# A change to a kernel

A Trainium2 kernel in Tile for eight cores. Each change is traced through the code before it is run; then its result is given, and at the end why.

## The inputs

From the reference program:

~~~python
kernel_name = 'mk_prb_d1_jaxref_r4_0d889c'
_drawn_inputs = setup_float32
def setup_float32(seed: int=0):
    np.random.seed(seed)
    _w = jnp.asarray
    def _L0_attn_setup():
        import jax, jax.numpy as jnp
        import numpy as np
        B, S, E, H = (2, 512, 512, 16)
        NOPE, ROPE, VD = (128, 64, 128)
        QH = NOPE + ROPE
        LORA = 128
        ROPE_THETA = 10000.0
        EPS = 1e-06
        def _rope(xp, cos, sin):
            d2 = xp.shape[-1] // 2
            x1, x2 = (xp[..., :d2], xp[..., d2:])
            return jnp.concatenate([x1 * cos - x2 * sin, x2 * cos + x1 * sin], axis=-1)
        key = jax.random.key(0)
        ks = jax.random.split(key, 5)
        sd = lambda n: 1.0 / np.sqrt(n)
        return {'x': jax.random.normal(ks[0], (B, S, E), jnp.float32), 'wq': jax.random.normal(ks[1], (E, H * QH), jnp.float32) * sd(E), 'wkv_a': jax.random.normal(ks[2], (E, LORA + ROPE), jnp.float32) * sd(E), 'wkv_b': jax.random.normal(ks[3], (LORA, H * (NOPE + VD)), jnp.float32) * sd(LORA), 'wo': jax.random.normal(ks[4], (H * VD, E), jnp.float32) * sd(H * VD), 'kv_norm_scale': jnp.ones((LORA,), jnp.float32)}
    _L0_attn_in = _L0_attn_setup()
    def _L0_ffn_setup():
        import math
        import jax, jax.numpy as jnp
        import numpy as np
        DIM = 512
        RANK = 8
        B, T = (4, 1024)
        def _orthogonal(key, n):
            a = jax.random.normal(key, (n, n), dtype=jnp.float32)
            q, r = jnp.linalg.qr(a)
            q = q * jnp.sign(jnp.diagonal(r))[None, :]
            return q
        key = jax.random.key(0)
        kx, kf = jax.random.split(key)
        x = jax.random.normal(kx, (B, T, DIM), dtype=jnp.float32)
        fkeys = jax.random.split(kf, RANK)
        factors = jnp.stack([_orthogonal(fkeys[r], DIM) * (r + 1) ** (-0.5) for r in range(RANK)])
        bias = jnp.zeros((DIM,), dtype=jnp.float32)
        return {'x': x, 'factors': factors, 'bias': bias}
    _L0_ffn_in = _L0_ffn_setup()
    _d = {'L0_attn_x': _L0_attn_in['x'], 'L0_attn_wq': _L0_attn_in['wq'], 'L0_attn_wkv_a': _L0_attn_in['wkv_a'], 'L0_attn_wkv_b': _L0_attn_in['wkv_b'], 'L0_attn_wo': _L0_attn_in['wo'], 'L0_attn_kv_norm_scale': _L0_attn_in['kv_norm_scale'], 'L0_ffn_factors': _L0_ffn_in['factors'], 'L0_ffn_bias': _L0_ffn_in['bias']}
    _x0 = _d['L0_attn_x']
    _d['L0_attn_x'] = jax.random.normal(jax.random.fold_in(jax.random.key(0), 1), (1, 2048, 512), dtype=_x0.dtype)
    del _x0
    return _d
def setup_float32(seed=0):
    import zlib
    import numpy as np
    out = dict(_drawn_inputs(seed))
    spreads = {'L0_attn_kv_norm_scale': (1.0, 0.2), 'L0_ffn_bias': (0.0, 0.1)}
    factors = {}
    for name, (base, spread) in spreads.items():
        noise = np.random.default_rng([zlib.crc32(name.encode()), seed]).standard_normal(out[name].shape)
        drawn = base * np.exp(spread * noise) if base else spread * noise
        out[name] = jnp.asarray(drawn.astype(out[name].dtype))
    for name, factor in factors.items():
        out[name] = (out[name] * factor).astype(out[name].dtype)
    return out
def setup_inputs():
    return {k: jnp.asarray(v).astype(jnp.bfloat16) for k, v in setup_float32(0).items()}
~~~

## The kernel

This version passes the check below.

~~~python
import ml_dtypes
import numpy as np
from concourse import bass, mybir
BF = mybir.dt.bfloat16
FP = mybir.dt.float32
ACT = mybir.ActivationFunctionType
ALU = mybir.AluOpType
ENG = mybir.EngineType
GROUPS = [list(range(8))]
S, E, H = 2048, 512, 16
NOPE, ROPE, VD, LORA = 128, 64, 128, 128
QH = NOPE + ROPE
SCALE = float(QH) ** -0.5
CORES = ("core_a", "core_b", "hbm")
def input_shard_spec():
    return {
        "L0_attn_wq": (None, CORES),
        "L0_attn_wkv_b": (None, CORES),
        "L0_attn_wo": (CORES, None),
        "L0_ffn_factors": (None, None, CORES),
    }
def _tables():
    bf = ml_dtypes.bfloat16
    inv = 1.0 / 10000.0 ** (np.arange(0, ROPE, 2, dtype=np.float32) / ROPE)
    per = np.zeros((8, 128, 512 + 128 + 16), np.float32)
    p = np.arange(128)
    i = np.arange(256)
    for c in range(8):
        pos = (8 * i + c).astype(np.float32)
        ang = pos[None, :] * inv[p % 32][:, None]
        per[c, :, 0:256] = np.cos(ang)
        per[c, :, 256:512] = np.sin(ang)
        ang2 = pos[:, None] * inv[None, :]
        cn = np.cos(ang2).reshape(2, 128, 32)
        sn = np.sin(ang2).reshape(2, 128, 32)
        per[c, :, 512:576] = cn.transpose(1, 0, 2).reshape(128, 64)
        per[c, :, 576:640] = sn.transpose(1, 0, 2).reshape(128, 64)
        r, j = p // 16, p % 16
        per[c, :, 640:656] = (8 * j + r)[:, None] <= (8 * np.arange(16) + c)[None, :]
    rot = np.zeros((128, 128), np.float32)
    for m in range(128):
        d = m % 64
        if d < 32:
            rot[m + 32, m] = -1.0
        else:
            rot[m - 32, m] = 1.0
    const = np.concatenate([np.eye(128, dtype=np.float32), rot], axis=1)
    return per.astype(bf), const.astype(bf)
def kernel(tc, ins, outs):
    nc = tc.nc
    x, wq = ins["L0_attn_x"], ins["L0_attn_wq"]
    wkva, wkvb = ins["L0_attn_wkv_a"], ins["L0_attn_wkv_b"]
    wo, kvs = ins["L0_attn_wo"], ins["L0_attn_kv_norm_scale"]
    fac, bias = ins["L0_ffn_factors"], ins["L0_ffn_bias"]
    out = outs[0]
    per_np, const_np = _tables()
    per_d = nc.inline_tensor(per_np, name="percore_tab")
    const_d = nc.inline_tensor(const_np, name="const_tab")
    with (
        tc.sbuf_pool(name="w", bufs=1) as W,
        tc.sbuf_pool(name="sm", bufs=1) as SM,
        tc.sbuf_pool(name="pp", bufs=2) as PP,
        tc.psum_pool(name="ps", bufs=6) as PS,
        tc.psum_pool(name="po", bufs=2) as PO,
    ):
        PG = W.tile([128, 8, 512], BF, name="PG")
        AG = [W.tile([128, 8, 512], BF, name=f"AG{a}") for a in range(2)]
        KG = W.tile([128, 8, 512], BF, name="KG")
        MG = W.tile([128, 8, 1024], BF, name="MG")
        FG = W.tile([128, 8, 256], BF, name="FG")
        YG = {B: W.tile([64, 8, E], BF, name=f"YG{B}") for B in range(4)}
        shared = [PG, *AG, KG, MG, FG, *YG.values()]
        with (
            tc.collective(replica_groups=GROUPS, shared_outs=[t[:] for t in shared], sems=len(shared)) as cc,
            tc.manual_schedule(engines={ENG.PE, ENG.Activation, ENG.DVE, ENG.SP, ENG.Pool}),
        ):
            sem = {id(t): s for t, s in zip(shared, cc.sems)}
            def gather(dst, src):
                inc = cc.remote_dma_broadcast_einops(
                    dst[:], src, remote_sem=sem[id(dst)], repeat="R p f -> S p R f"
                )
                return lambda: cc.wait_inc(sem[id(dst)], inc, acquire=[dst[:]])
            pid = nc.sync.partition_id()
            cst = W.tile([128, 256], BF, name="cst")
            nc.scalar.dma_start(out=cst[:], in_=const_d[:, :])
            ident, rot = cst[:, 0:128], cst[:, 128:256]
            wq_sb = W.tile([128, 4, 2 * QH], BF, name="wq_sb")
            nc.scalar.dma_start(out=wq_sb[:], in_=wq[:, :].rearrange("(k p) n -> p k n", p=128))
            wkvb_sb = W.tile([128, 2, 256], BF, name="wkvb_sb")
            nc.scalar.dma_start(out=wkvb_sb[:], in_=wkvb[:, :].rearrange("p (h n) -> p h n", h=2))
            x_v = x[:, :, :].rearrange("o (t p c) e -> (o c) p t e", t=2, p=128, c=8)
            x_sb = W.tile([128, 2, E], BF, name="x_sb")
            for t in range(2):
                nc.sync.dma_start(
                    out=x_sb[:, t, :],
                    in_=x_v[bass.ds(pid, 1), :, t, :].rearrange("c p e -> (c p) e"),
                )
            wkva_sb = W.tile([128, 4, 192], BF, name="wkva_sb")
            nc.sync.dma_start(out=wkva_sb[:], in_=wkva[:, :].rearrange("(k p) n -> p k n", p=128))
            per = W.tile([128, 656], BF, name="per")
            nc.sync.dma_start(out=per[:], in_=per_d[bass.ds(pid, 1), :, :].rearrange("c p e -> (c p) e"))
            wo_sb = W.tile([128, 2, E], BF, name="wo_sb")
            nc.sync.dma_start(out=wo_sb[:], in_=wo[:, :].rearrange("(h p) e -> p h e", p=128))
            kvs_sb = W.tile([128, 1], BF, name="kvs_sb")
            nc.sync.dma_start(out=kvs_sb[:], in_=kvs[:].rearrange("(p o) -> p o", o=1))
            fac_sb = W.tile([128, 8, 256], BF, name="fac_sb")
            nc.sync.dma_start(
                out=fac_sb[:].rearrange("p r (k e) -> p (r k) e", k=4),
                in_=fac[:, :, :].rearrange("r (k p) e -> p (r k) e", p=128),
            )
            bias_sb = W.tile([128, E], BF, name="bias_sb")
            nc.sync.dma_start(out=bias_sb[:], in_=bias[:].rearrange("(o e) -> o e", o=1).to_broadcast([128, E]))
            eps = W.tile([128, 2], FP, name="eps")
            nc.vector.memset(eps[:, 0:1], 1e-5)
            nc.vector.memset(eps[:, 1:2], 1e-6)
            ones = W.tile([128, 128], BF, name="ones")
            nc.vector.memset(ones[:], 1.0)
            nc.scalar.preload_act_table_set("natural_log_exp_and_others")
            pesh = W.tile([128, 4, 2, 64], BF, name="pesh")
            for a in range(2):
                nc.vector.tensor_copy(pesh[:, :, a, :], wq_sb[:, :, QH * a + NOPE:QH * (a + 1)])
            wait_P = gather(PG, pesh[:].rearrange("p k a n -> p (k a n)"))
            wqT = W.tile([128, 2, 512], BF, name="wqT")
            wbT = W.tile([128, 2, 2, 128], BF, name="wbT")
            tq = []
            for a in range(2):
                tp = PS.tile([128, 4, 128], BF, name="tq", tag="s")
                tq.append(tp)
                for k in range(4):
                    nc.tensor.transpose(tp[:, k, :], wq_sb[:, k, QH * a:QH * a + NOPE], ident)
            tb = PS.tile([128, 2, 2, 128], BF, name="tb", tag="s")
            for a in range(2):
                for j in range(2):
                    nc.tensor.transpose(tb[:, a, j, :], wkvb_sb[:, a, 128 * j:128 * j + 128], ident)
            for a in range(2):
                nc.scalar.copy(wqT[:, a, :], tq[a][:].rearrange("p k n -> p (k n)"))
            nc.vector.tensor_copy(wbT[:], tb[:])
            xn = W.tile([128, 2, E], BF, name="xn")
            st = SM.tile([128, 2, 6], FP, name="st")
            mv = SM.tile([128, 2, 2], FP, name="mv")
            lg = SM.tile([128, 2], FP, name="lg")
            rs = SM.tile([128, 2], FP, name="rs")
            xnT = W.tile([128, 4, 256], BF, name="xnT")
            for t in range(2):
                nc.vector.bn_stats(out=st[:, t, :], in_=x_sb[:, t, :])
                nc.vector.bn_aggr(out=mv[:, t, :], in_=st[:, t, :])
                nc.scalar.activation(lg[:, t:t + 1], mv[:, t, 1:2], ACT.Ln, bias=eps[:, 0:1])
                nc.scalar.activation(rs[:, t:t + 1], lg[:, t:t + 1], ACT.Exp, scale=-0.5)
            ash = W.tile([128, 2, 512], BF, name="ash")
            wait_A = []
            for a in range(2):
                pa = PS.tile([128, 4, 128], FP, name="pa", tag="s")
                for k in range(4):
                    nc.tensor.matmul(
                        pa[:, k, :], lhsT=wqT[:, a, 128 * k:128 * k + 128], rhs=wbT[:, a, 0, :], start=True, stop=True
                    )
                nc.scalar.copy(ash[:, a, :], pa[:].rearrange("p k n -> p (k n)"))
                wait_A.append(gather(AG[a], ash[:, a, :]))
            for t in range(2):
                nc.vector.tensor_scalar(
                    xn[:, t, :], x_sb[:, t, :], mv[:, t, 0:1], rs[:, t:t + 1], ALU.subtract, ALU.mult
                )
                tp = PS.tile([128, 4, 128], BF, name="tp", tag="s")
                for k in range(4):
                    nc.tensor.transpose(tp[:, k, :], xn[:, t, k * 128:(k + 1) * 128], ident)
                nc.vector.tensor_copy(xnT[:, :, t * 128:(t + 1) * 128], tp[:])
            kva = PS.tile([128, 2, 256], FP, name="kva", tag="s")
            for t in range(2):
                for k in range(4):
                    nc.tensor.matmul(
                        kva[:, t, 0:192], lhsT=xnT[:, k, t * 128:(t + 1) * 128], rhs=wkva_sb[:, k, :],
                        start=(k == 0), stop=(k == 3),
                    )
            sq = SM.tile([128, 2, 128], FP, name="sq")
            ss = SM.tile([128, 2], FP, name="ss")
            for t in range(2):
                nc.scalar.activation(sq[:, t, :], kva[:, t, 0:128], ACT.Square, accum_out=ss[:, t:t + 1])
            krs = SM.tile([128, 2], FP, name="krs")
            nc.scalar.activation(krs[:], ss[:], ACT.Ln, bias=eps[:, 1:2], scale=1.0 / LORA)
            nc.scalar.activation(krs[:], krs[:], ACT.Exp, scale=-0.5)
            kn = SM.tile([128, 4, 128], BF, name="kn")
            cosn = per[:, 512:576].rearrange("p (t d) -> p t d", t=2)
            sinn = per[:, 576:640].rearrange("p (t d) -> p t d", t=2)
            k1, k2 = kva[:, :, 128:160], kva[:, :, 160:192]
            r1 = SM.tile([128, 2, 32], FP, name="r1")
            r2 = SM.tile([128, 2, 32], FP, name="r2")
            r3 = SM.tile([128, 2, 32], FP, name="r3")
            r4 = SM.tile([128, 2, 32], FP, name="r4")
            nc.vector.tensor_tensor(r1[:], k1, cosn, ALU.mult)
            nc.vector.tensor_tensor(r2[:], k2, sinn, ALU.mult)
            nc.vector.tensor_tensor(r3[:], k2, cosn, ALU.mult)
            nc.vector.tensor_tensor(r4[:], k1, sinn, ALU.mult)
            nc.vector.tensor_tensor(kn[:, 2:4, 0:32], r1[:], r2[:], ALU.subtract)
            nc.vector.tensor_tensor(kn[:, 2:4, 32:64], r3[:], r4[:], ALU.add)
            nc.vector.tensor_copy(kn[:, 2:4, 64:128], kn[:, 2:4, 0:64])
            for t in range(2):
                nc.vector.tensor_scalar(kn[:, t, :], kva[:, t, 0:128], krs[:, t:t + 1], None, ALU.mult)
            kvs_f = SM.tile([128, 1], FP, name="kvs_f")
            nc.vector.tensor_copy(kvs_f[:], kvs_sb[:])
            msh = W.tile([128, 2, E], BF, name="msh")
            for a in range(2):
                pm = PS.tile([128, E], FP, name="pm", tag="s")
                nc.tensor.matmul(pm[:], lhsT=wbT[:, a, 1, :], rhs=wo_sb[:, a, :], start=True, stop=True)
                nc.scalar.copy(msh[:, a, :], pm[:])
            ktp = PS.tile([128, 4, 128], BF, name="ktp", tag="s")
            for s in (2, 3, 0, 1):
                nc.tensor.transpose(ktp[:, s, :], kn[:, s, :], ident)
            kloc = W.tile([128, 512], BF, name="kloc")
            nc.scalar.copy(kloc[:, 256:512], ktp[:, 2:4, :].rearrange("p a b -> p (a b)"))
            nc.vector.tensor_scalar(
                kloc[:, 0:256], ktp[:, 0:2, :].rearrange("p a b -> p (a b)"), kvs_f[:], None, ALU.mult
            )
            wait_K = gather(KG, kloc[:])
            wait_M = gather(MG, msh[:].rearrange("p a e -> p (a e)"))
            fs = SM.tile([128, 256], FP, name="fs")
            nc.gpsimd.tensor_tensor(fs[:], fac_sb[:, 0], fac_sb[:, 1], ALU.add)
            for r in range(2, 8):
                nc.gpsimd.tensor_tensor(fs[:], fs[:], fac_sb[:, r], ALU.add)
            fb = W.tile([128, 256], BF, name="fb")
            nc.gpsimd.tensor_scalar(fb[:], fs[:], float(8.0 ** -0.5), None, ALU.mult)
            wait_F = gather(FG, fb[:])
            xb = W.tile([128, 2, E], FP, name="xb")
            for t in range(2):
                nc.gpsimd.tensor_tensor(xb[:, t, :], x_sb[:, t, :], bias_sb[:], ALU.add)
            qpe = W.tile([128, 8, 256], BF, name="qpe")
            cosT = per[:, 0:256].unsqueeze(1).to_broadcast([128, 2, 256])
            sinT = per[:, 256:512].unsqueeze(1).to_broadcast([128, 2, 256])
            wait_P()
            pbs = {}
            def pe_proj(g):
                pq = PS.tile([128, 2, 256], FP, name="pq", tag="s")
                for b in range(2):
                    for k in range(4):
                        nc.tensor.matmul(
                            pq[:, b, :], lhsT=PG[:, 2 * g + b, 128 * k:128 * k + 128],
                            rhs=xnT[:, k, :], start=(k == 0), stop=(k == 3),
                        )
                pb = PP.tile([128, 2, 256], BF, name="pb", tag="pb")
                nc.scalar.copy(pb[:], pq[:])
                pbs[g] = pb
            def pe_rot(g):
                pb = pbs[g]
                pr = PS.tile([128, 2, 256], FP, name="pr", tag="s")
                nc.tensor.matmul(
                    pr[:].rearrange("p a b -> p (a b)"), lhsT=rot, rhs=pb[:].rearrange("p a b -> p (a b)"),
                    start=True, stop=True,
                )
                t1 = PP.tile([128, 2, 256], BF, name="t1", tag="t1")
                t2 = PP.tile([128, 2, 256], BF, name="t2", tag="t2")
                nc.vector.tensor_tensor(t1[:], pb[:], cosT, ALU.mult)
                nc.vector.tensor_tensor(t2[:], pr[:], sinT, ALU.mult)
                nc.vector.tensor_tensor(qpe[:, 2 * g:2 * g + 2, :], t1[:], t2[:], ALU.add)
            for g in range(4):
                pe_proj(g)
                if g:
                    pe_rot(g - 1)
            qab = W.tile([128, 2, 8, 256], BF, name="qab")
            KT = W.tile([128, 2, 16, 128], BF, name="KT")
            V = W.tile([128, 16, 128], BF, name="V")
            n = 0
            for a in range(2):
                wait_A[a]()
                for g in range(4):
                    ps = PS.tile([128, 2, 256], FP, name="qa", tag="s")
                    for b in range(2):
                        for k in range(4):
                            nc.tensor.matmul(
                                ps[:, b, :], lhsT=AG[a][:, 2 * g + b, 128 * k:128 * k + 128],
                                rhs=xnT[:, k, :], start=(k == 0), stop=(k == 3),
                            )
                    if a == 0 and g == 0:
                        pe_rot(3)
                    (nc.vector.tensor_copy if n % 2 else nc.scalar.copy)(qab[:, a, 2 * g:2 * g + 2, :], ps[:])
                    n += 1
            wait_K()
            for g in range(4):
                for a in range(2):
                    (nc.vector.tensor_copy if a == 0 else nc.scalar.copy)(
                        KT[:, a, 4 * g:4 * g + 4, :].rearrange("p t (r j) -> p t r j", r=8),
                        KG[:, :, 256 * a + 64 * g:256 * a + 64 * g + 64].rearrange("p r (t j) -> p t r j", j=16),
                    )
                tp = PS.tile([128, 4, 128], BF, name="tp", tag="s")
                for k in range(4):
                    nc.tensor.transpose(tp[:, k, :], KT[:, 0, 4 * g + k, :], ident)
                nc.vector.tensor_copy(V[:, 4 * g:4 * g + 4, :], tp[:])
            wait_M()
            wait_F()
            mask = per[:, 640:656]
            batches = [(B, t0) for B in (3, 2, 1, 0) for t0 in range(0, 4 * B + 4, 2)]
            o, acc, sp, Pt, on = {}, {}, {}, {}, {}
            def lo_of(B, t):
                return max(0, 16 * (t - 4 * B))
            def scores(B, t0):
                i0 = 64 * B
                for t in (t0, t0 + 1):
                    lo = lo_of(B, t)
                    for a in range(2):
                        s = PS.tile([128, 512], FP, name="s", tag="s")
                        sp[B, t, a] = s[:, 0:8 * (64 - lo)]
                        nc.tensor.matmul(
                            sp[B, t, a].rearrange("p (h i) -> p h i", h=8), lhsT=KT[:, 0, t, :],
                            rhs=qab[:, a, :, i0 + lo:i0 + 64], start=True, stop=False,
                        )
                for t in (t0, t0 + 1):
                    lo = lo_of(B, t)
                    for a in range(2):
                        nc.tensor.matmul(
                            sp[B, t, a].rearrange("p (h i) -> p h i", h=8),
                            lhsT=KT[64 * a:64 * a + 64, 1, t, :],
                            rhs=qpe[64 * a:64 * a + 64, :, i0 + lo:i0 + 64], start=False, stop=True,
                        )
            def probs(B, t0):
                if t0 == 0:
                    acc[B] = PP.tile([128, 16, 64], BF, name="acc", tag="acc", bufs=2)
                for t in (t0, t0 + 1):
                    lo = lo_of(B, t)
                    w = 64 - lo
                    P = PP.tile([128, 1024], BF, name="P", tag="P", bufs=8)
                    for a in range(2):
                        nc.scalar.activation(P[:, 8 * w * a:8 * w * (a + 1)], sp[B, t, a], ACT.Exp, scale=SCALE)
                    Pv = P[:, 0:16 * w].rearrange("p (h i) -> p h i", h=16)
                    Pt[B, t] = Pv
                    if t >= 4 * B:
                        nc.vector.tensor_tensor(
                            Pv[:, :, 0:16], Pv[:, :, 0:16], mask.unsqueeze(1).to_broadcast([128, 16, 16]), ALU.mult
                        )
                    if t == 0:
                        nc.vector.tensor_copy(acc[B][:], Pv)
                    else:
                        nc.vector.tensor_tensor(acc[B][:, :, lo:64], acc[B][:, :, lo:64], Pv, ALU.add)
            def pv(B, t0):
                if t0 == 0:
                    o[B] = [PO.tile([128, 8, 64], FP, name=f"o{a}", tag="o") for a in range(2)]
                for t in (t0, t0 + 1):
                    lo = lo_of(B, t)
                    for a in range(2):
                        nc.tensor.matmul(
                            o[B][a][:, :, lo:64], lhsT=V[:, t, :], rhs=Pt[B, t][:, 8 * a:8 * a + 8, :],
                            start=(t == 0), stop=(t == 4 * B + 3),
                        )
            def normalise(B):
                osb = []
                for a in range(2):
                    t = PP.tile([128, 8, 64], FP, name="osb", tag="osb", bufs=2)
                    nc.vector.tensor_copy(t[:], o[B][a][:])
                    osb.append(t)
                on[B] = PP.tile([128, 16, 64], BF, name="on", tag="on", bufs=2)
                Ls = []
                for a in range(2):
                    L = PS.tile([128, 8, 64], FP, name="L", tag="s")
                    nc.tensor.matmul(L[:], lhsT=ones[:], rhs=acc[B][:, 8 * a:8 * a + 8, :], start=True, stop=True)
                    Ls.append(L)
                for a in range(2):
                    lnl = PP.tile([128, 8, 64], FP, name="lnl", tag="lnl", bufs=2)
                    rl = PP.tile([128, 8, 64], FP, name="rl", tag="rl", bufs=2)
                    nc.scalar.activation(lnl[:], Ls[a][:], ACT.Ln)
                    nc.scalar.activation(rl[:], lnl[:], ACT.Exp, scale=-1.0)
                    nc.vector.tensor_tensor(on[B][:, 8 * a:8 * a + 8, :], osb[a][:], rl[:], ALU.mult)
            def project(B):
                i0 = 64 * B
                T, p0 = B // 2, 64 * (B % 2)
                y = PS.tile([128, E], FP, name="y", tag="s")
                for k in range(4):
                    c = k % 2
                    nc.tensor.matmul(
                        y[64 * c:64 * c + 64, :].rearrange("p (r e) -> p r e", r=8),
                        lhsT=xnT[:, k, i0:i0 + 64], rhs=FG[:, :, 64 * k:64 * k + 64],
                        start=(k < 2), stop=False,
                    )
                for r in range(8):
                    for a in range(2):
                        nc.tensor.matmul(
                            y[64 * a:64 * a + 64, :], lhsT=on[B][:, 8 * a + r, :],
                            rhs=MG[:, r, 512 * a:512 * a + 512], start=False, stop=(r == 7),
                        )
                u = PP.tile([64, E], FP, name="u", tag="u", bufs=2)
                nc.vector.tensor_tensor(u[:], y[64:128, :], xb[p0:p0 + 64, T, :], ALU.add)
                yb = PP.tile([64, E], BF, name="yb", tag="yb", bufs=4)
                nc.vector.tensor_tensor(yb[:], y[0:64, :], u[:], ALU.add)
                gather(YG[B], yb[:])()
                nc.sync.dma_start(
                    out=out[0, 512 * B:512 * B + 512, :].rearrange("(p c) e -> p c e", c=8), in_=YG[B][:]
                )
            todo = []
            prev = None
            for n, b in enumerate(batches + [None]):
                if b is not None:
                    scores(*b)
                    probs(*b)
                if prev is not None:
                    pv(*prev)
                    B, t0 = prev
                    if t0 == 4 * B + 2:
                        normalise(B)
                        todo.append((n + 2, B))
                while todo and (todo[0][0] <= n or b is None):
                    project(todo.pop(0)[1])
                prev = b
~~~

## The check

Each version is built for the chip and then run in the instruction-level simulator with its race detector on. The run must end, and the outputs must be finite and agree with the reference within bounds. A version can fail by a data race, a semaphore race, a deadlock, NaN or inf, wrong values, a read of memory that it has not written, or a refusal by the build. The simulator fills memory that was never written with NaN and refuses most reads of bytes that still belong to an earlier tile. Tile gives a tile its slot at its first write; tiles of one tag take their slots in the order in which the code first writes them, while other ready work may be reordered; a deadlock over slots is found when the kernel is built.

## Change 1, to the kernel above

~~~diff
--- before.py
+++ after.py
@@ -10,6 +10,7 @@
 S, E, H = 2048, 512, 16
 NOPE, ROPE, VD, LORA = 128, 64, 128, 128
 QH = NOPE + ROPE
+LIMIT = 1e14
 SCALE = float(QH) ** -0.5
 CORES = ("core_a", "core_b", "hbm")
 def input_shard_spec():
@@ -44,8 +45,12 @@
             rot[m + 32, m] = -1.0
         else:
             rot[m - 32, m] = 1.0
+    nmask = np.zeros((8, 64, 512), np.float32)
+    key = (8 * (16 * np.arange(4)[:, None, None] + np.arange(16)[None, None, :]) + np.arange(8)[None, :, None]).reshape(-1)
+    for c in range(8):
+        nmask[c] = np.where(key[None, :] <= 8 * np.arange(64)[:, None] + c, 0.0, -1e30)
     const = np.concatenate([np.eye(128, dtype=np.float32), rot], axis=1)
-    return per.astype(bf), const.astype(bf)
+    return per.astype(bf), const.astype(bf), nmask.astype(bf)
 def kernel(tc, ins, outs):
     nc = tc.nc
     x, wq = ins["L0_attn_x"], ins["L0_attn_wq"]
@@ -53,9 +58,10 @@
     wo, kvs = ins["L0_attn_wo"], ins["L0_attn_kv_norm_scale"]
     fac, bias = ins["L0_ffn_factors"], ins["L0_ffn_bias"]
     out = outs[0]
-    per_np, const_np = _tables()
+    per_np, const_np, nmask_np = _tables()
     per_d = nc.inline_tensor(per_np, name="percore_tab")
     const_d = nc.inline_tensor(const_np, name="const_tab")
+    nmask_d = nc.inline_tensor(nmask_np, name="nmask_tab")
     with (
         tc.sbuf_pool(name="w", bufs=1) as W,
         tc.sbuf_pool(name="sm", bufs=1) as SM,
@@ -68,24 +74,24 @@
         KG = W.tile([128, 8, 512], BF, name="KG")
         MG = W.tile([128, 8, 1024], BF, name="MG")
         FG = W.tile([128, 8, 256], BF, name="FG")
-        YG = {B: W.tile([64, 8, E], BF, name=f"YG{B}") for B in range(4)}
-        shared = [PG, *AG, KG, MG, FG, *YG.values()]
+        YP = [W.tile([128, 8, E], BF, name=f"YP{T}") for T in range(2)]
+        YG = {B: YP[B // 2][64 * (B % 2):64 * (B % 2) + 64] for B in range(4)}
+        shared = [PG[:], *[t[:] for t in AG], KG[:], MG[:], FG[:], *YG.values()]
         with (
-            tc.collective(replica_groups=GROUPS, shared_outs=[t[:] for t in shared], sems=len(shared)) as cc,
+            tc.collective(replica_groups=GROUPS, shared_outs=[*[t for t in shared[:6]], *[t[:] for t in YP]], sems=len(shared)) as cc,
             tc.manual_schedule(engines={ENG.PE, ENG.Activation, ENG.DVE, ENG.SP, ENG.Pool}),
         ):
-            sem = {id(t): s for t, s in zip(shared, cc.sems)}
+            sems = list(cc.sems)
             def gather(dst, src):
-                inc = cc.remote_dma_broadcast_einops(
-                    dst[:], src, remote_sem=sem[id(dst)], repeat="R p f -> S p R f"
-                )
-                return lambda: cc.wait_inc(sem[id(dst)], inc, acquire=[dst[:]])
+                sem = sems.pop()
+                inc = cc.remote_dma_broadcast_einops(dst, src, remote_sem=sem, repeat="R p f -> S p R f")
+                return lambda: cc.wait_inc(sem, inc, acquire=[dst])
             pid = nc.sync.partition_id()
+            wq_sb = W.tile([128, 4, 2 * QH], BF, name="wq_sb")
+            nc.scalar.dma_start(out=wq_sb[:], in_=wq[:, :].rearrange("(p k) n -> p k n", k=4))
             cst = W.tile([128, 256], BF, name="cst")
             nc.scalar.dma_start(out=cst[:], in_=const_d[:, :])
             ident, rot = cst[:, 0:128], cst[:, 128:256]
-            wq_sb = W.tile([128, 4, 2 * QH], BF, name="wq_sb")
-            nc.scalar.dma_start(out=wq_sb[:], in_=wq[:, :].rearrange("(k p) n -> p k n", p=128))
             wkvb_sb = W.tile([128, 2, 256], BF, name="wkvb_sb")
             nc.scalar.dma_start(out=wkvb_sb[:], in_=wkvb[:, :].rearrange("p (h n) -> p h n", h=2))
             x_v = x[:, :, :].rearrange("o (t p c) e -> (o c) p t e", t=2, p=128, c=8)
@@ -96,21 +102,32 @@
                     in_=x_v[bass.ds(pid, 1), :, t, :].rearrange("c p e -> (c p) e"),
                 )
             wkva_sb = W.tile([128, 4, 192], BF, name="wkva_sb")
-            nc.sync.dma_start(out=wkva_sb[:], in_=wkva[:, :].rearrange("(k p) n -> p k n", p=128))
+            nc.sync.dma_start(out=wkva_sb[:], in_=wkva[:, :].rearrange("(p k) n -> p k n", k=4))
             per = W.tile([128, 656], BF, name="per")
-            nc.sync.dma_start(out=per[:], in_=per_d[bass.ds(pid, 1), :, :].rearrange("c p e -> (c p) e"))
             wo_sb = W.tile([128, 2, E], BF, name="wo_sb")
-            nc.sync.dma_start(out=wo_sb[:], in_=wo[:, :].rearrange("(h p) e -> p h e", p=128))
             kvs_sb = W.tile([128, 1], BF, name="kvs_sb")
-            nc.sync.dma_start(out=kvs_sb[:], in_=kvs[:].rearrange("(p o) -> p o", o=1))
             fac_sb = W.tile([128, 8, 256], BF, name="fac_sb")
-            nc.sync.dma_start(
-                out=fac_sb[:].rearrange("p r (k e) -> p (r k) e", k=4),
-                in_=fac[:, :, :].rearrange("r (k p) e -> p (r k) e", p=128),
-            )
             bias_sb = W.tile([128, E], BF, name="bias_sb")
-            nc.sync.dma_start(out=bias_sb[:], in_=bias[:].rearrange("(o e) -> o e", o=1).to_broadcast([128, E]))
-            eps = W.tile([128, 2], FP, name="eps")
+            nmask = W.tile([64, 512], BF, name="nmask")
+            def late_loads():
+                nc.vector.memset(per[:, 655:656], 0.0)
+                nc.sync.dma_start(out=per[:], in_=per_d[bass.ds(pid, 1), :, :].rearrange("c p e -> (c p) e"))
+                nc.sync.dma_start(out=kvs_sb[:], in_=kvs[:].rearrange("(p o) -> p o", o=1))
+            def later_loads():
+                nc.vector.memset(wo_sb[:, 1, E - 1:E], 0.0)
+                nc.sync.dma_start(out=wo_sb[:], in_=wo[:, :].rearrange("(h p) e -> p h e", p=128))
+                nc.sync.dma_start(
+                    out=fac_sb[:].rearrange("p r (k e) -> p r k e", k=4),
+                    in_=fac[:, :, :].rearrange("r (p k) e -> p r k e", k=4),
+                )
+                nc.sync.dma_start(
+                    out=bias_sb[:], in_=bias[:].rearrange("(o e) -> o e", o=1).to_broadcast([128, E])
+                )
+                nc.sync.dma_start(out=nmask[:], in_=nmask_d[bass.ds(pid, 1), :, :].rearrange("c p e -> (c p) e"))
+            eps = W.tile([128, 3], FP, name="eps")
+            rsum = W.tile([128, 8], FP, name="rsum")
+            good = W.tile([128, 8], FP, name="good")
+            nc.vector.memset(eps[:, 2:3], 1e-18)
             nc.vector.memset(eps[:, 0:1], 1e-5)
             nc.vector.memset(eps[:, 1:2], 1e-6)
             ones = W.tile([128, 128], BF, name="ones")
@@ -119,7 +136,8 @@
             pesh = W.tile([128, 4, 2, 64], BF, name="pesh")
             for a in range(2):
                 nc.vector.tensor_copy(pesh[:, :, a, :], wq_sb[:, :, QH * a + NOPE:QH * (a + 1)])
-            wait_P = gather(PG, pesh[:].rearrange("p k a n -> p (k a n)"))
+            wait_P = gather(PG[:], pesh[:].rearrange("p k a n -> p (k a n)"))
+            late_loads()
             wqT = W.tile([128, 2, 512], BF, name="wqT")
             wbT = W.tile([128, 2, 2, 128], BF, name="wbT")
             tq = []
@@ -155,14 +173,14 @@
                         pa[:, k, :], lhsT=wqT[:, a, 128 * k:128 * k + 128], rhs=wbT[:, a, 0, :], start=True, stop=True
                     )
                 nc.scalar.copy(ash[:, a, :], pa[:].rearrange("p k n -> p (k n)"))
-                wait_A.append(gather(AG[a], ash[:, a, :]))
+                wait_A.append(gather(AG[a][:], ash[:, a, :]))
             for t in range(2):
                 nc.vector.tensor_scalar(
                     xn[:, t, :], x_sb[:, t, :], mv[:, t, 0:1], rs[:, t:t + 1], ALU.subtract, ALU.mult
                 )
                 tp = PS.tile([128, 4, 128], BF, name="tp", tag="s")
                 for k in range(4):
-                    nc.tensor.transpose(tp[:, k, :], xn[:, t, k * 128:(k + 1) * 128], ident)
+                    nc.tensor.transpose(tp[:, k, :], xn[:, t, :].rearrange("p (q k) -> p k q", k=4)[:, k, :], ident)
                 nc.vector.tensor_copy(xnT[:, :, t * 128:(t + 1) * 128], tp[:])
             kva = PS.tile([128, 2, 256], FP, name="kva", tag="s")
             for t in range(2):
@@ -197,11 +215,6 @@
                 nc.vector.tensor_scalar(kn[:, t, :], kva[:, t, 0:128], krs[:, t:t + 1], None, ALU.mult)
             kvs_f = SM.tile([128, 1], FP, name="kvs_f")
             nc.vector.tensor_copy(kvs_f[:], kvs_sb[:])
-            msh = W.tile([128, 2, E], BF, name="msh")
-            for a in range(2):
-                pm = PS.tile([128, E], FP, name="pm", tag="s")
-                nc.tensor.matmul(pm[:], lhsT=wbT[:, a, 1, :], rhs=wo_sb[:, a, :], start=True, stop=True)
-                nc.scalar.copy(msh[:, a, :], pm[:])
             ktp = PS.tile([128, 4, 128], BF, name="ktp", tag="s")
             for s in (2, 3, 0, 1):
                 nc.tensor.transpose(ktp[:, s, :], kn[:, s, :], ident)
@@ -210,18 +223,27 @@
             nc.vector.tensor_scalar(
                 kloc[:, 0:256], ktp[:, 0:2, :].rearrange("p a b -> p (a b)"), kvs_f[:], None, ALU.mult
             )
-            wait_K = gather(KG, kloc[:])
-            wait_M = gather(MG, msh[:].rearrange("p a e -> p (a e)"))
-            fs = SM.tile([128, 256], FP, name="fs")
-            nc.gpsimd.tensor_tensor(fs[:], fac_sb[:, 0], fac_sb[:, 1], ALU.add)
-            for r in range(2, 8):
-                nc.gpsimd.tensor_tensor(fs[:], fs[:], fac_sb[:, r], ALU.add)
-            fb = W.tile([128, 256], BF, name="fb")
-            nc.gpsimd.tensor_scalar(fb[:], fs[:], float(8.0 ** -0.5), None, ALU.mult)
-            wait_F = gather(FG, fb[:])
+            wait_K = gather(KG[:], kloc[:])
+            later_loads()
+            msh = W.tile([128, 2, E], BF, name="msh")
+            waits = []
+            def vo_product(a):
+                pm = PS.tile([128, E], FP, name="pm", tag="s")
+                nc.tensor.matmul(pm[:], lhsT=wbT[:, a, 1, :], rhs=wo_sb[:, a, :], start=True, stop=True)
+                nc.vector.tensor_copy(msh[:, a, :], pm[:])
+                if a == 1:
+                    waits.append(gather(MG[:], msh[:].rearrange("p a e -> p (a e)")))
             xb = W.tile([128, 2, E], FP, name="xb")
-            for t in range(2):
-                nc.gpsimd.tensor_tensor(xb[:, t, :], x_sb[:, t, :], bias_sb[:], ALU.add)
+            def ffn_sum():
+                fs = SM.tile([128, 256], FP, name="fs")
+                nc.gpsimd.tensor_tensor(fs[:], fac_sb[:, 0], fac_sb[:, 1], ALU.add)
+                for r in range(2, 8):
+                    nc.gpsimd.tensor_tensor(fs[:], fs[:], fac_sb[:, r], ALU.add)
+                fb = W.tile([128, 256], BF, name="fb")
+                nc.gpsimd.tensor_scalar(fb[:], fs[:], float(8.0 ** -0.5), None, ALU.mult)
+                waits.append(gather(FG[:], fb[:]))
+                for t in range(2):
+                    nc.gpsimd.tensor_tensor(xb[:, t, :], x_sb[:, t, :], bias_sb[:], ALU.add)
             qpe = W.tile([128, 8, 256], BF, name="qpe")
             cosT = per[:, 0:256].unsqueeze(1).to_broadcast([128, 2, 256])
             sinT = per[:, 256:512].unsqueeze(1).to_broadcast([128, 2, 256])
@@ -254,9 +276,20 @@
                 pe_proj(g)
                 if g:
                     pe_rot(g - 1)
-            qab = W.tile([128, 2, 8, 256], BF, name="qab")
             KT = W.tile([128, 2, 16, 128], BF, name="KT")
             V = W.tile([128, 16, 128], BF, name="V")
+            def keys(g, eng):
+                for a in range(2):
+                    eng[a](
+                        KT[:, a, 4 * g:4 * g + 4, :].rearrange("p t (r j) -> p t r j", r=8),
+                        KG[:, :, 256 * a + 64 * g:256 * a + 64 * g + 64].rearrange("p r (t j) -> p t r j", j=16),
+                    )
+            def values(g):
+                tp = PS.tile([128, 4, 128], BF, name="tp", tag="s")
+                for k in range(4):
+                    nc.tensor.transpose(tp[:, k, :], KT[:, 0, 4 * g + k, :], ident)
+                nc.vector.tensor_copy(V[:, 4 * g:4 * g + 4, :], tp[:])
+            qab = W.tile([128, 2, 8, 256], BF, name="qab")
             n = 0
             for a in range(2):
                 wait_A[a]()
@@ -272,19 +305,13 @@
                         pe_rot(3)
                     (nc.vector.tensor_copy if n % 2 else nc.scalar.copy)(qab[:, a, 2 * g:2 * g + 2, :], ps[:])
                     n += 1
-            wait_K()
-            for g in range(4):
-                for a in range(2):
-                    (nc.vector.tensor_copy if a == 0 else nc.scalar.copy)(
-                        KT[:, a, 4 * g:4 * g + 4, :].rearrange("p t (r j) -> p t r j", r=8),
-                        KG[:, :, 256 * a + 64 * g:256 * a + 64 * g + 64].rearrange("p r (t j) -> p t r j", j=16),
-                    )
-                tp = PS.tile([128, 4, 128], BF, name="tp", tag="s")
-                for k in range(4):
-                    nc.tensor.transpose(tp[:, k, :], KT[:, 0, 4 * g + k, :], ident)
-                nc.vector.tensor_copy(V[:, 4 * g:4 * g + 4, :], tp[:])
-            wait_M()
-            wait_F()
+                    if a == 1 and g == 1:
+                        wait_K()
+                        keys(0, (nc.vector.tensor_copy, nc.scalar.copy))
+                    if a == 1 and g == 2:
+                        keys(1, (nc.gpsimd.tensor_copy, nc.gpsimd.tensor_copy))
+            values(0)
+            ffn_sum()
             mask = per[:, 640:656]
             batches = [(B, t0) for B in (3, 2, 1, 0) for t0 in range(0, 4 * B + 4, 2)]
             o, acc, sp, Pt, on = {}, {}, {}, {}, {}
@@ -344,7 +371,7 @@
                     t = PP.tile([128, 8, 64], FP, name="osb", tag="osb", bufs=2)
                     nc.vector.tensor_copy(t[:], o[B][a][:])
                     osb.append(t)
-                on[B] = PP.tile([128, 16, 64], BF, name="on", tag="on", bufs=2)
+                on[B] = W.tile([128, 16, 64], BF, name=f"on{B}")
                 Ls = []
                 for a in range(2):
                     L = PS.tile([128, 8, 64], FP, name="L", tag="s")
@@ -353,13 +380,57 @@
                 for a in range(2):
                     lnl = PP.tile([128, 8, 64], FP, name="lnl", tag="lnl", bufs=2)
                     rl = PP.tile([128, 8, 64], FP, name="rl", tag="rl", bufs=2)
-                    nc.scalar.activation(lnl[:], Ls[a][:], ACT.Ln)
-                    nc.scalar.activation(rl[:], lnl[:], ACT.Exp, scale=-1.0)
+                    nc.scalar.activation(lnl[:], Ls[a][:], ACT.Ln, bias=eps[:, 2:3])
+                    c = 2 * B + a
+                    nc.scalar.activation(rl[:], lnl[:], ACT.Exp, scale=-1.0, accum_out=rsum[:, c:c + 1])
                     nc.vector.tensor_tensor(on[B][:, 8 * a:8 * a + 8, :], osb[a][:], rl[:], ALU.mult)
-            def project(B):
+                for a in range(2):
+                    c = 2 * B + a
+                    junk = PP.tile([128, 8, 64], BF, name="junk", tag="junk", bufs=2)
+                    nc.vector.tensor_scalar(
+                        junk[:], Ls[a][:], LIMIT, None, op0=ALU.is_le, op1=ALU.min, accum_out=good[:, c:c + 1]
+                    )
+            def true_max_softmax(B):
+                i0, n = 64 * B, 512 * (B + 1)
+                for h in range(16):
+                    a, r = h // 8, h % 8
+                    for g in range(B + 1):
+                        nc.tensor.matmul(
+                            sl_s[:], lhsT=qab[:, a, r, i0:i0 + 64],
+                            rhs=KT[:, 0, 4 * g:4 * g + 4, :].rearrange("p t k -> p (t k)"), start=True, stop=False,
+                        )
+                        nc.tensor.matmul(
+                            sl_s[:], lhsT=qpe[64 * a:64 * a + 64, r, i0:i0 + 64],
+                            rhs=KT[64 * a:64 * a + 64, 1, 4 * g:4 * g + 4, :].rearrange("p t k -> p (t k)"),
+                            start=False, stop=True,
+                        )
+                        if g == B:
+                            nc.vector.tensor_tensor(sc[:, 512 * g:512 * g + 512], sl_s[:], nmask[:], ALU.add)
+                        else:
+                            nc.vector.tensor_copy(sc[:, 512 * g:512 * g + 512], sl_s[:])
+                    nc.vector.tensor_reduce(out=m[:, 0:1], in_=sc[:, 0:n], op=ALU.max, axis=mybir.AxisListType.X)
+                    nc.vector.tensor_scalar(m[:, 1:2], m[:, 0:1], -SCALE, None, ALU.mult)
+                    nc.scalar.activation(
+                        pn[:, 0:n], sc[:, 0:n], ACT.Exp, bias=m[:, 1:2], scale=SCALE, accum_out=m[:, 2:3]
+                    )
+                    nc.vector.reciprocal(m[:, 3:4], m[:, 2:3])
+                    nc.vector.tensor_scalar(pn[:, 0:n], pn[:, 0:n], m[:, 3:4], None, ALU.mult)
+                    for g in range(B + 1):
+                        for k in range(4):
+                            c = 512 * g + 128 * k
+                            nc.tensor.transpose(sl_t[:, k, :], pn[:, c:c + 128], ident[0:64, 0:64])
+                        nc.vector.tensor_copy(pt[:], sl_t[:])
+                        for k in range(4):
+                            nc.tensor.matmul(
+                                po[:], lhsT=V[:, 4 * g + k, :], rhs=pt[:, k, :],
+                                start=(g == 0 and k == 0), stop=(g == B and k == 3),
+                            )
+                    nc.vector.tensor_copy(on[B][:, h, :], po[:])
+            ys = {}
+            def ffn(B):
                 i0 = 64 * B
-                T, p0 = B // 2, 64 * (B % 2)
                 y = PS.tile([128, E], FP, name="y", tag="s")
+                ys[B] = y
                 for k in range(4):
                     c = k % 2
                     nc.tensor.matmul(
@@ -367,32 +438,63 @@
                         lhsT=xnT[:, k, i0:i0 + 64], rhs=FG[:, :, 64 * k:64 * k + 64],
                         start=(k < 2), stop=False,
                     )
+            def project(B):
+                T, p0 = B // 2, 64 * (B % 2)
+                y = ys[B]
                 for r in range(8):
                     for a in range(2):
                         nc.tensor.matmul(
                             y[64 * a:64 * a + 64, :], lhsT=on[B][:, 8 * a + r, :],
                             rhs=MG[:, r, 512 * a:512 * a + 512], start=False, stop=(r == 7),
                         )
-                u = PP.tile([64, E], FP, name="u", tag="u", bufs=2)
-                nc.vector.tensor_tensor(u[:], y[64:128, :], xb[p0:p0 + 64, T, :], ALU.add)
-                yb = PP.tile([64, E], BF, name="yb", tag="yb", bufs=4)
-                nc.vector.tensor_tensor(yb[:], y[0:64, :], u[:], ALU.add)
-                gather(YG[B], yb[:])()
+                ut = PP.tile([128, E], FP, name="u", tag="u", bufs=2)
+                yt = PP.tile([128, E], BF, name="yb", tag="yb", bufs=2)
+                u, yb = ut[p0:p0 + 64, :], yt[p0:p0 + 64, :]
+                nc.vector.tensor_tensor(u, y[64:128, :], xb[p0:p0 + 64, T, :], ALU.add)
+                nc.vector.tensor_tensor(yb, y[0:64, :], u, ALU.add)
+                gather(YG[B], yb)()
                 nc.sync.dma_start(
-                    out=out[0, 512 * B:512 * B + 512, :].rearrange("(p c) e -> p c e", c=8), in_=YG[B][:]
+                    out=out[0, 512 * B:512 * B + 512, :].rearrange("(p c) e -> p c e", c=8), in_=YG[B]
                 )
-            todo = []
             prev = None
             for n, b in enumerate(batches + [None]):
                 if b is not None:
                     scores(*b)
                     probs(*b)
+                if n in (0, 2, 4):
+                    values(n // 2 + 1)
+                    if n < 4:
+                        keys(n // 2 + 2, (nc.gpsimd.tensor_copy, nc.gpsimd.tensor_copy))
+                if n in (5, 6):
+                    vo_product(n - 5)
                 if prev is not None:
                     pv(*prev)
                     B, t0 = prev
                     if t0 == 4 * B + 2:
                         normalise(B)
-                        todo.append((n + 2, B))
-                while todo and (todo[0][0] <= n or b is None):
-                    project(todo.pop(0)[1])
                 prev = b
+            for w in waits:
+                w()
+            gg = SM.tile([128, 4], FP, name="gg")
+            gj = SM.tile([128, 8], FP, name="gj")
+            ok = SM.tile([128, 1], mybir.dt.int32, name="ok")
+            nc.vector.tensor_scalar(gj[:], rsum[:], LIMIT, None, op0=ALU.is_le, op1=ALU.min, accum_out=gg[:, 0:1])
+            nc.vector.tensor_scalar(gj[:], good[:], 0.5, None, op0=ALU.is_ge, op1=ALU.min, accum_out=gg[:, 1:2])
+            nc.vector.tensor_tensor(ok[:], gg[:, 0:1], gg[:, 1:2], ALU.mult)
+            for B in (3, 2, 1, 0):
+                ffn(B)
+            okv = nc.values_load(
+                ok[0:1, 0:1], engines=(ENG.PE, ENG.Activation, ENG.DVE), min_val=0, max_val=1
+            )
+            sl_s = PO.tile([64, 512], FP, name="sl_s", tag="o")
+            po = PO.tile([128, 64], FP, name="sl_o", tag="o")
+            sl_t = PS.tile([128, 4, 64], BF, name="sl_t", tag="s")
+            sc = W.tile([64, 2048], FP, name="sc")
+            pn = W.tile([64, 2048], BF, name="pn")
+            pt = W.tile([128, 4, 64], BF, name="pt")
+            m = W.tile([64, 4], FP, name="m")
+            with tc.If(okv < 1, preferred_fallthrough_block=False):
+                for B in (3, 2, 1, 0):
+                    true_max_softmax(B)
+            for B in (3, 2, 1, 0):
+                project(B)
~~~

### Trace

1. The hunks in order.
 - `LIMIT`, the `nmask` table and `nmask_d`.
 - `YG` becomes 64-partition halves of two `YP` tiles; `sems.pop()` replaces the id dictionary.
 - wq, wkva and fac loads change from `(k p)` to `(p k)`; late loads move into two functions, with memsets in front.
 - `eps` gains a column; `rsum` and `good` are new.
 - xn transposes become strided.
 - `msh` and the factor sum become `vo_product` and `ffn_sum`.
 - Key and value building is split over the loop, partly on GpSimd.
 - `normalise` gains sums and a check; `on` moves to `W`.
 - `true_max_softmax` is new, under `tc.If`.
 - `project` splits into `ffn` and `project`, all run at the end.

2. Semaphores. `len(shared)` is 6 + 4 = 10. Gathers are PG, AG0, AG1, KG, FG, MG and four YG: ten pops, each semaphore used once and captured by its own lambda (`sem` is local to `gather`). Every core runs the same trace, so the pairing agrees. `shared[:6]` is PG, AG0, AG1, KG, MG, FG, and the two YP tiles cover all halves. No two gathers meet one wait.

3. Contraction order. Does every operand on xnT use e = 4q + k? `xn[...].rearrange("p (q k) -> p k q", k=4)[:, k, :]` puts feature 4q+k at partition q of block k. wkva `(p k)` gives row 4p+k, and wq the same, so pesh/PG agree. `wqT` block k has column q for row 4q+k, thus `pa[:, k, :]` and AG agree. fac `r (p k) e` places row 4p+k at column 64k of FG, which `ffn` reads as `64 * k`. For k=0 and k=3 all four weights match; bn_stats ignores order.

4. Late loads. `per` is first read at cosn, after `late_loads()`; `kvs_sb` likewise. `wo_sb` is read in `vo_product`, bias and fac in `ffn_sum`, both traced after `later_loads()`. The memset on DVE and the DMA over the same bytes are write-after-write, a dependence that Tile tracks. Could SP and DVE wait on each other? The per memset follows only the pesh copies, which need wq from the scalar queue. The wo memset follows kloc, which needs kvs, sent earlier on SP. The chain runs one way.

5. Keys and values. After the qab copy at a=1, g=1, `wait_K()` then keys(0); at g=2 keys(1) on GpSimd, SBUF to SBUF, which is legal. values(0) follows. Trip n=0: scores read t=0,1 (group 0), then values(1) and keys(2). n=2: t=4,5, group 1 present; values(2), keys(3). n=4: t=8,9 in group 2, written at n=0; values(3). n=6: t=12,13, written at n=2. pv at n=3 reads V group 1, at n=7 group 3. Each write comes before its read, so no NaN enters there.

6. PSUM slots. Tag `s` has 6 banks. Trip n=5 takes four score tiles, then pm; the scores are released by Exp, pm by a DVE copy. At a batch end, two L tiles follow four scores; ACT reads L for Ln, then DVE reads it for junk. Is that a collision? The Trainium skill says that ScalarE and VectorE on one bank × quadrant at once collide even for reads; Tile serialises same-bank access of two engines. The next scores need those slots, and DVE needs nothing from them to finish. At the end four `y` tiles stay live, sl_t is the fifth, sl_s and po take the two `o` slots after the osb copies of B=0. No cycle.

7. The `y` accumulation now straddles the branch. k=0 starts partitions 0–63, k=1 starts 64–127: different quadrants of one bank, so neither start clears the other's bits, by the Trainium skill's zero-region rule. k=2,3 and project use start=False. The branch writes other banks. The last r=7 stops. The sum is complete.

8. The check value. `rsum[:, 2B+a]` covers columns 0–7 for B in 0..3; `good` the same columns. Every L row is equal across partitions because lhsT is `ones`, so `ok[0:1, 0:1]` stands for all. Normalised q and k give scaled scores near unit size, L at most some thousands, far under 1e14; is_le gives 1, min gives 1, the product is 1 as int32. The branch is not taken. The bias 1e-18 is negligible beside L ≥ a positive diagonal term. Whether op1 with no second scalar folds into accum_out is builder behaviour not printed; the form is used uniformly.

9. The untaken body must still build. sl_s is [64,512] fp32, one bank; sl_t is bf16 from bf16 pn with ident[0:64,0:64]; po is [128,64] with K=128. Row operands for qpe and KT both start at 64a. `nmask` with PSUM sl_s is one PSUM input. Names sc, pn, pt, m are bound before the call. Engines are PE, ACT, DVE, exactly the loaded registers. If taken, P·V lands at on[B][:, h, :], h = 8a + r, which project reads.

10. Space, KiB per partition. Gathered tiles 8+16+8+16+4+16=68; inputs with nmask about 17.3; the middle tiles (ones to qab) about 41.8; on 8, sc 8, pn 4, pt 0.5: about 147.5. SM about 4.5. PP: pb/t1/t2 6, acc 4, P 16, osb/lnl/rl/junk 14, u 4, yb 2: 46. Total about 198 of about 208, roughly 10 to spare, and growth is small since YP saves 16.

11. Output tail. u and yb start at p0; xb starts at p0 too, y is in PSUM, so SBUF inputs share a quadrant, and yb's partitions match YG[B]. Does the third project (B=1) overwrite B=3's yb slot too soon? With bufs=2 the slot waits for its accessors, the send included. YP halves are disjoint in partitions, so the out DMA of one half does not meet the arrival of the other. `waits` holds FG then MG, both waited on before ffn and project.

12. Weighing. No fault was met. The riskiest new access is project's read of `on[B]` and `y` across the conditional; it is closed by `normalise` having written `on[B]` on the untaken path and by `start=False` onto bits set in `ffn`. Some doubt remains over builder rules for the If and the accumulator form. The forecast is a pass.

Verdict before the run: it passes the check (chance of passing: 74 in 100).

### Result

The version passed the check.

## Why change 1 passed

A near version deadlocked:

~~~text
concourse.bass_interp.DeadlockException: Deadlock detected!
Tile ps_1122 (needed by I-1120, BassTileConditionalBlock from kernel.py::496) is waiting for a slot of tag 's' of pool 'ps' (bufs=6); only 4 of that tag's slots are held (by y_1088, y_1093, y_1098, y_1103), but this control-flow block can't start until as many are free as its body uses.
If the tiles on a line above must be live at the same time, raise bufs= for their tag or give some of them another tag.
Core 0, ins I-4161, InstMatmult from kernel.py::453 deadlocked waiting for instruction I-1190, InstTensorCopy from kernel.py::435 to complete in instruction I-4161
[cut]
~~~

From that version to this one:

~~~diff
--- before.py
+++ after.py
@@ -395,24 +395,20 @@
                 for h in range(16):
                     a, r = h // 8, h % 8
-                    sc = PP.tile([64, 2048], FP, name="sc", tag="sc", bufs=1)
                     for g in range(B + 1):
-                        ps = PS.tile([64, 512], FP, name="ps", tag="s")
-                        nc.tensor.matmul(
-                            ps[:], lhsT=qab[:, a, r, i0:i0 + 64],
+                        nc.tensor.matmul(
+                            sl_s[:], lhsT=qab[:, a, r, i0:i0 + 64],
                             rhs=KT[:, 0, 4 * g:4 * g + 4, :].rearrange("p t k -> p (t k)"), start=True, stop=False,
                         )
                         nc.tensor.matmul(
-                            ps[:], lhsT=qpe[64 * a:64 * a + 64, r, i0:i0 + 64],
+                            sl_s[:], lhsT=qpe[64 * a:64 * a + 64, r, i0:i0 + 64],
                             rhs=KT[64 * a:64 * a + 64, 1, 4 * g:4 * g + 4, :].rearrange("p t k -> p (t k)"),
                             start=False, stop=True,
                         )
                         if g == B:
-                            nc.vector.tensor_tensor(sc[:, 512 * g:512 * g + 512], ps[:], nmask[:], ALU.add)
+                            nc.vector.tensor_tensor(sc[:, 512 * g:512 * g + 512], sl_s[:], nmask[:], ALU.add)
                         else:
-                            nc.vector.tensor_copy(sc[:, 512 * g:512 * g + 512], ps[:])
-                    m = PP.tile([64, 4], FP, name="m", tag="m", bufs=1)
+                            nc.vector.tensor_copy(sc[:, 512 * g:512 * g + 512], sl_s[:])
                     nc.vector.tensor_reduce(out=m[:, 0:1], in_=sc[:, 0:n], op=ALU.max, axis=mybir.AxisListType.X)
                     nc.vector.tensor_scalar(m[:, 1:2], m[:, 0:1], -SCALE, None, ALU.mult)
-                    pn = PP.tile([64, 2048], BF, name="pn", tag="pn", bufs=1)
                     nc.scalar.activation(
                         pn[:, 0:n], sc[:, 0:n], ACT.Exp, bias=m[:, 1:2], scale=SCALE, accum_out=m[:, 2:3]
@@ -420,12 +416,9 @@
                     nc.vector.reciprocal(m[:, 3:4], m[:, 2:3])
                     nc.vector.tensor_scalar(pn[:, 0:n], pn[:, 0:n], m[:, 3:4], None, ALU.mult)
-                    po = PO.tile([128, 64], FP, name="po", tag="o")
                     for g in range(B + 1):
-                        tp = PS.tile([128, 4, 64], BF, name="tpn", tag="s")
                         for k in range(4):
                             c = 512 * g + 128 * k
-                            nc.tensor.transpose(tp[:, k, :], pn[:, c:c + 128], ident[0:64, 0:64])
-                        pt = PP.tile([128, 4, 64], BF, name="pt", tag="pt", bufs=1)
-                        nc.vector.tensor_copy(pt[:], tp[:])
+                            nc.tensor.transpose(sl_t[:, k, :], pn[:, c:c + 128], ident[0:64, 0:64])
+                        nc.vector.tensor_copy(pt[:], sl_t[:])
                         for k in range(4):
                             nc.tensor.matmul(
@@ -494,4 +487,11 @@
                 ok[0:1, 0:1], engines=(ENG.PE, ENG.Activation, ENG.DVE), min_val=0, max_val=1
             )
+            sl_s = PO.tile([64, 512], FP, name="sl_s", tag="o")
+            po = PO.tile([128, 64], FP, name="sl_o", tag="o")
+            sl_t = PS.tile([128, 4, 64], BF, name="sl_t", tag="s")
+            sc = W.tile([64, 2048], FP, name="sc")
+            pn = W.tile([64, 2048], BF, name="pn")
+            pt = W.tile([128, 4, 64], BF, name="pt")
+            m = W.tile([64, 4], FP, name="m")
             with tc.If(okv < 1, preferred_fallthrough_block=False):
                 for B in (3, 2, 1, 0):
~~~

The tightest place is bank slots at the conditional. Tag `s` has `bufs=6`, and all four `ffn(B)` calls run before `tc.If`. Their `y` tiles stay live until `project(B)`, which is traced after the block, so two slots remain.

The near version created `ps` and `tpn` (tag `s`) inside the body, once per `g` for each head. Its message gives the rule: the block "can't start until as many are free as its body uses", and "only 4 of that tag's slots are held (by y_1088, y_1093, y_1098, y_1103)". Two free slots were too few. The `y` tiles could only be released after the block, and the block waited for slots: a cycle. How many slots that body claimed is not printed, but, counted from the hunk headers, kernel.py::453 (I-4161) is the matmul of `project` that reads `on[B]`, and kernel.py::435 (I-1190) is the body's `nc.vector.tensor_copy(on[B][:, h, :], po[:])`, so `project` waits for the block. This deadlock was found while building, so no program reached a chip.

Here `sl_s` and `po` are created once, before `tc.If`, in tag `o`, whose two slots are free after the last `osb` copies. `sl_t` is the one tag-`s` tile, so the count is 4 + 1 = 5 of 6. `sc`, `pn`, `pt` and `m` sit in `W`. The rule comes from the message; the count comes from the code.

The trace in hindsight. The trace reached the pass by its real cause. Step 6 decided it: "sl_t is the fifth", with `sl_s` and `po` in tag `o`. It did not state the message's block rule, but its count meets it.

Step 4 is false: "follows only the pesh copies"; three `eps` memsets and the `ones` memset also precede it on DVE, none of which waits on a load, so its chain stands.

Step 11 is false: "both waited on before ffn and project"; `wait_inc` executes nothing, and the reads of `FG` in `ffn` and `MG` in `project` carry the waits.

Step 8 guessed score sizes and left the accumulator form open. The pass shows that the build accepts the accumulator form; it shows neither the score sizes nor whether the branch was taken. Step 12's doubt over the If is settled for this build.

To carry over. When a change adds a Tile conditional across which tiles of a tag stay held, count for that tag the tiles held across it plus the tiles its body takes against `bufs`, as tiles released only after the block cannot make room for it.
